# A change to a kernel

A Trainium2 kernel in raw Bass. Each change is traced through the code before it is run; then its result is given, and at the end why.

## The inputs

From the reference program:

~~~python
kernel_name = 'mk_prb_d1_jaxref_r4_0e6463'
~~~

The reference program's inputs, by name, type and shape:

~~~text
L0_attn_x: float32 [4, 2048, 256]
L0_attn_Wq: float32 [256, 256]
L0_attn_Wk: float32 [256, 256]
L0_attn_Wv: float32 [256, 256]
L0_attn_Wo: float32 [256, 256]
L0_ffn_w_gate: float32 [704, 256]
L0_ffn_w_up: float32 [704, 256]
L0_ffn_w_down: float32 [256, 704]
~~~

## The kernel

This version passes the check below. Parts that the changes do not touch are left out, as marked.

~~~python
from contextlib import ExitStack
import numpy as np
import concourse.bass as bass
from concourse import mybir
from concourse.bass import ds
ALU = mybir.AluOpType
ACT = mybir.ActivationFunctionType
F32 = mybir.dt.float32
I32 = mybir.dt.int32
BF16 = mybir.dt.bfloat16
AX = mybir.AxisListType
P = 128
BATCH, SEQ, DIM, HEADS, INNER = 4, 2048, 256, 16, 704
HEAD = DIM // HEADS
KT = DIM // P
GROUP = 512
GT = GROUP // P
TILES = BATCH * SEQ // P
GROUPS = BATCH * SEQ // GROUP
HG = 4
HGS = HEADS // HG
GU = 2 * INNER
IT = -(-INNER // P)
FP4_BLOCK = 16
FP4_DOWN = 1.0 - 2.0 ** -21
LN_EPS = 1e-5
MASK = -3.0e38
PARTS = 3
TERMS_Q = (0, 1, 2, 0, 1, 0)
TERMS_K = (0, 0, 0, 1, 1, 2)
TERMS = len(TERMS_Q)
ROWS = TERMS * HEAD
ROWS_M = ROWS + PARTS
VW = 2 * HEAD
QB = SEQ // GROUP
KB = SEQ // P
ITERS = HGS * BATCH
OUTW = HG * HEAD
OT = GT * OUTW
LEAD = 0.52
TOP_APART, OUT_APART = 6, 3
LAST_TILES = 4
WEIGH_AT = 3
MASK_WEIGHT = 1.5
class Chain:
    def __init__(self, eng, sem):
        self.eng, self.sem, self.base, self.n = eng, sem, 0, 0
    def enter(self, base):
        self.base, self.n = base, 0
    def __call__(self, ins):
        self.n += 1
        ins.then_inc(self.sem, 1)
        self.eng.wait_ge(self.sem, self.base + self.n)
def loop(nc, eng, count):
    return nc.Fori(0, count, engines=[eng.engine], hint_back_edge=True)
def await_on(sp, passed, sem, value):
    sp.wait_ge(sem, value)
    sp.sem_inc(passed, 1)
def fp4(nc, link, src, out, amax, scale, inv, scaled, magic):
    shape = [src.shape[0], src.shape[1] // FP4_BLOCK, FP4_BLOCK]
    def blocks(ap):
        return ap.rearrange("p (n b) -> p n b", b=FP4_BLOCK)
    def spread(ap):
        return ap.unsqueeze(2).broadcast_to(shape)
    link(nc.vector.tensor_reduce(amax, blocks(src), AX.X, ALU.max, apply_absolute_value=True))
    nc.vector.tensor_scalar(scale, amax, 1.0 / 6.0, 1e-12, ALU.mult, ALU.max)
    link(nc.vector.tensor_scalar(inv, amax, 1.0 / (6.0 * FP4_DOWN), 1e-12 / FP4_DOWN, ALU.mult, ALU.max))
    link(nc.vector.reciprocal(inv, inv))
    link(nc.vector.tensor_tensor(blocks(scaled), blocks(src), spread(inv), ALU.mult))
    link(nc.vector.tensor_scalar(magic.bitcast(I32), scaled.bitcast(I32), 0x7FFFFFFF, None, ALU.bitwise_and))
    link(nc.vector.tensor_scalar(magic, magic, 1.25, 2.0 ** 22, ALU.max, ALU.mult))
    link(nc.vector.tensor_tensor(scaled, scaled, magic, ALU.add))
    link(nc.vector.tensor_tensor(scaled, scaled, magic, ALU.subtract))
    return nc.vector.tensor_tensor(blocks(out), blocks(scaled), spread(scale), ALU.mult)
FP4_LINKS = 8
def norm_ffn_qkv(nc, d, x_all, woT, identf):
    with ExitStack() as ctx:
        def sb(name, shape, dtype=F32):
            return ctx.enter_context(nc.sbuf_tensor(name, shape, dtype))
        def sem(name):
            return ctx.enter_context(nc.semaphore(name))
        gu = ctx.enter_context(nc.psum_tensor("gu", [P, 2, 3 * 512], F32))
        misc = ctx.enter_context(nc.psum_tensor("misc", [P, 2, 512], F32))
# ... lines 84 to 141 left out
        sp_passed = sem("sp_passed1")
        block = ctx.enter_context(nc.Block())
        GU_ROWS = slice(0, 6), slice(6, GU // P)
        HALF = GT // 2
        ahead = [("x", 0), ("x", 1)] + [("qk", f) for f in range(4)]
        lead = [(*job, 0) for job in ahead] + [("v", 0, 0), ("xq", 0, 0), ("xq", 1, 0)]
        def turned_hidden(t):
            return [("h0", t, 0), ("h1", t, 0)]
        def jobs(more):
            step = [("gu", 0, 0), ("gu", 1, 0), ("v", 1, 0), ("v", 2, 0), *turned_hidden(0), ("gu", 2, 0), ("down", 0, 0),
                    *turned_hidden(1), ("gu", 3, 0), ("down", 1, 0), ("v", 3, 0), *turned_hidden(2),
                    ("x", 0, 1), ("x", 1, 1), ("down", 2, 0), ("qk", 0, 1), ("qk", 1, 1), ("qk", 2, 1), ("qk", 3, 1),
                    *turned_hidden(3), ("xq", 0, 1), ("v", 0, 1), ("down", 3, 0), ("xq", 1, 1)]
            return [job for job in step if more or not job[2]]
        def numbered(step):
            return {job: n for n, job in enumerate(job for job in step if job[0] != "gu")}
        LEAD = len(lead)
        job_no = {None: numbered(lead), True: numbered(jobs(True)), False: numbered(jobs(False))}
        BANK_JOBS = len(job_no[True]) // 2
        assert len(job_no[True]) % 2 == 0
        def bank_use(g, more, job):
            n = job_no[more][job]
            if more is None:
                return n % 2, n // 2
            return (LEAD + n) % 2, g * BANK_JOBS + (LEAD + n) // 2
        w_jobs = [("gu", k, r) for k in range(KT) for r in (0, 4, 8)] + [("down", i, 0) for i in (0, 2, 4, 5)]
        def wait_full(eng, g, more, job):
            bank, uses = bank_use(g, more, job)
            eng.wait_ge(bank_full[bank], uses + 1)
        def wait_taken(eng, g, more, job):
            bank, uses = bank_use(g, more, job)
            eng.wait_ge(bank_free[bank], uses + 2)
        @block.sync
        def _(sp):
            xr = d["x"].rearrange("(t p) k -> p t k", p=P)
            wr = d["w_gu"].rearrange("(r p) k -> p r k", p=P)
            sp.dma_start(x_all[:, 0:GT, :], xr[:, 0:GT, :]).then_inc(x_first, 16)
            for n, rows in enumerate(GU_ROWS):
                sp.dma_start(wgu_raw[:, rows, :], wr[:, rows, :]).then_inc(gu_loaded[n], 16)
            sp.dma_start(wd_raw[:], d["w_down"].rearrange("(r p) k -> p r k", p=P)).then_inc(w_loaded, 16)
            sp.dma_start(identf[:], d["identf"]).then_inc(w_loaded, 16)
            sp.dma_start(wqkvT[:], d["wqkvT"].rearrange("(t p) n -> p t n", p=P)).then_inc(w_loaded, 16)
            sp.dma_start(woT[:], d["woT"].rearrange("(t p) n -> p t n", p=P)).then_inc(w_loaded, 16)
            for g in range(1, GROUPS):
                sp.dma_start(x_all[:, g * GT:(g + 1) * GT, :], xr[:, g * GT:(g + 1) * GT, :]).then_inc(x_loaded, 16)
            def group(g, more):
                await_on(sp, sp_passed, turned_ready, g + 1)
                sp.dma_start(cs[:, 0, :], d["cos"][:, ds(g * GROUP, GROUP)]).then_inc(cs_loaded, 16)
                sp.dma_start(cs[:, 1, :], d["sin"][:, ds(g * GROUP, GROUP)]).then_inc(cs_loaded, 16)
                for p, (ready, start) in enumerate(((part1_ready, 0), (part2_ready, 0), (part3_ready, 1))):
                    await_on(sp, sp_passed, ready, g + 1 + start)
                    for f in range(4):
                        first = HEAD // 2 * (f % 2)
                        dst = d["qkp"][p, f // 2, :, ds(g, 1), first:first + HEAD // 2].rearrange(
                            "h g e a c -> h (g e a) c")
                        sp.dma_start(dst, parts[:, p, f, :]).then_inc(parts_stored, 16)
                for t in (GT - 2, GT - 1):
                    wait_taken(sp, g, more, ("v", t, 0))
                    sp.sem_inc(sp_passed, 1)
                sp.dma_start(d["vscr"][:, ds(g, 1)].rearrange("h g p c -> p (h g) c"),
                             vt[:].rearrange("p h t a b -> p h (t a b)")).then_inc(v_stored, 16)
            with sp.Fori(0, GROUPS - 1) as g:
                group(g, True)
            group(GROUPS - 1, False)
            await_on(sp, sp_passed, parts_stored, GROUPS * PARTS * 4 * 16 + 1)
            await_on(sp, sp_passed, v_stored, GROUPS * 16 + 1)
        @block.tensor
        def _(pe):
            pe.wait_ge(w_loaded, 4 * 16)
            for n, (kind, a, r0) in enumerate(w_jobs):
                if n >= 2:
                    pe.wait_ge(w_taken[n % 2], n // 2)
                pe.wait_ge(w_quantised, 2 if kind == "gu" else 3)
                if kind == "gu":
                    for r in range(r0, min(r0 + 4, GU // P)):
                        mm = nc.tensor.transpose(misc[:, n % 2, (r - r0) * P:(r - r0 + 1) * P],
                                                 wgu_raw[:, r, a * P:(a + 1) * P], identf[:])
                else:
                    for i in ((a, a + 1) if a < 4 else (a,)):
                        w = min(P, INNER - i * P)
                        for k in range(KT):
                            c = (i - a) * DIM + k * P
                            mm = nc.tensor.transpose(misc[0:w, n % 2, c:c + P], wd_raw[:, k, i * P:i * P + w], identf[:])
                mm.then_inc(w_turned, 1)
            pe.wait_ge(w_taken[0], len(w_jobs) // 2)
            pe.wait_ge(w_taken[1], len(w_jobs) // 2)
            pe.wait_ge(pads_set, 2)
            def job(g, more, kind, t, ahead):
                group = ahead if g is None else g + ahead
                if kind == "gu":
# ... lines 232 to 234 left out
                    for c0 in range(0, GU, 512):
                        w = min(512, GU - c0)
                        for k in range(KT):
                            mm = nc.tensor.matmul(gu[:, t % 2, c0:c0 + w], xT[:, KT + k, t * P:(t + 1) * P],
                                                  wguT[:, k, c0:c0 + w], start=(k == 0), stop=(k == KT - 1))
                    mm.then_inc(gu_full, 1)
                    return
                b, uses = bank_use(g, more, (kind, t, ahead))
# ... lines 243 to 272 left out
                else:
                    for i in range(IT):
                        mm = nc.tensor.matmul(bank[:, 0:DIM], hT[:, t % 2, i, :], wdT[:, i, :],
                                              start=(i == 0), stop=(i == IT - 1))
                mm.then_inc(bank_full[b], 1)
            for kind, t, ahead in lead:
                job(None, None, kind, t, ahead)
            wait_taken(pe, None, None, ("xq", 0, 0))
            with pe.Fori(0, GROUPS - 1) as g:
                for kind, t, ahead in jobs(True):
# ... lines 283 to 285 left out
        @block.scalar
        def _(act):
            def norm(g, t):
                nc.scalar.activation(xn[:, t, :], x_all[:, ds(g * GT + t, 1), :].rearrange("p a b -> p (a b)"),
                                     ACT.Identity, scale=rstd[:, ds(g * GT + t, 1)],
                                     bias=nmr[:, ds(g * GT + t, 1)]).then_inc(xn_ready, 1)
            def deviation(tiles, done):
                act.wait_ge(var_ready, done)
                nc.scalar.activation(std[:, tiles], var[:, tiles], ACT.Sqrt).then_inc(std_ready, 1)
            deviation(slice(0, GT), 1)
            act.wait_ge(ln_ready, 1)
            for t in range(GT):
                norm(0, t)
            for n, (kind, a, r0) in enumerate(w_jobs):
                act.wait_ge(w_turned, n + 1)
                if kind == "gu":
                    w = min(4, GU // P - r0) * P
# ... lines 303 to 309 left out
            def take(g, more, kind, t, ahead):
                group = ahead if g is None else g + ahead
                bank = misc[:, bank_use(g, more, (kind, t, ahead))[0], :]
                wait_full(act, g, more, (kind, t, ahead))
                if kind in ("x", "xq"):
                    k0 = 0 if kind == "x" else KT
                    dst = xT[:, k0:k0 + KT, t * HALF * P:(t + 1) * HALF * P]
                    src = bank.rearrange("p (k c) -> p k c", c=HALF * P)
                elif kind == "qk":
                    if t == 0:
                        act.wait_ge(rest_ready, group + 1)
                    dst, src = raw[:, t, :], bank
                elif kind == "v":
                    if t == 0:
                        act.wait_ge(v_stored, group * 16 + 1)
                    dst = vt[:, :, t, :, 0:HEAD]
                    src = bank[:, 0:DIM].rearrange("p (g h e) -> p g h e", g=HGS, h=HG)
# ... lines 327 to 332 left out
            def group(g, more):
                for kind, t, ahead in jobs(more):
                    if kind == "gu":
                        act.wait_ge(gu_full, g * GT + t + 1)
                        nc.scalar.activation(silu[:, t % 2, :], gu[:, t % 2, 0:INNER], ACT.Silu).then_inc(silu_ready, 1)
                        if t == 1 and more:
                            act.wait_ge(ln_ready, 2)
                            for u in range(GT):
                                norm(g + 1, u)
                    elif kind != "down":
                        take(g, more, kind, t, ahead)
                    if (kind, t) == ("h1", 0):
                        act.wait_ge(rope_ready, g + 2)
                        act.wait_ge(parts_stored, g * (PARTS * 4 * 16) + 1)
                        nc.scalar.copy(parts[:, 0, :, :], raw[:]).then_inc(part1_ready, 1)
                    if (kind, t) == ("h1", 1):
                        act.wait_ge(rest_ready, g + 2)
                        nc.scalar.copy(parts[:, 1, :, :], turned[:]).then_inc(part2_ready, 1)
            for kind, t, ahead in lead:
# ... lines 352 to 356 left out
        @block.gpsimd
        def _(pool):
            nc.gpsimd.memset(vt[:], 1.0).then_inc(pads_set, 1)
            for s, n in ((bank_free[0], 1), (bank_free[1], 1), (gu_free, 2), (turned_ready, 1), (rope_ready, 1),
                         (rest_ready, 1), (part3_ready, 1), (parts_stored, 1), (v_stored, 1)):
                pool.sem_inc(s, n)
        @block.vector
        def _(dve):
            link = Chain(dve, dve_chain)
            nc.vector.memset(wdT[64:P, IT - 1, :], 0.0)
            nc.vector.memset(hq[:, :, INNER:IT * P], 0.0).then_inc(pads_set, 1)
            def quantise_w(piece, done):
                w = piece.shape[1]
                b = w // FP4_BLOCK
                room = [a.rearrange("p a b -> p (a b)")[:, 0:w] for a in (raw, turned)]
                fp4(nc, link, piece, piece, amax[:, 0:b], scale[:, 0:b], inv[:, 0:b], *room).then_inc(w_quantised, 1)
                dve.wait_ge(w_quantised, done)
            def variances(tiles):
                at = slice(tiles.start, tiles.stop)
# ... lines 376 to 386 left out
                nc.vector.tensor_tensor(v, v, sd, ALU.add).then_inc(var_ready, 1)
            def reciprocals(tiles, done):
                m, sd, v, r, n = (a[:, tiles.start:tiles.stop] for a in (mean, std, var, rstd, nmr))
                dve.wait_ge(std_ready, done)
                link(nc.vector.reciprocal(r, sd))
                link(nc.vector.tensor_tensor(n, r, r, ALU.mult))
                link(nc.vector.tensor_tensor(n, n, v, ALU.mult))
                link(nc.vector.tensor_scalar(n, n, -0.5, 1.5, ALU.mult, ALU.add))
                link(nc.vector.tensor_tensor(r, r, n, ALU.mult))
                nc.vector.scalar_tensor_tensor(out=n, in0=m, scalar=-1.0, in1=r, op0=ALU.mult,
                                               op1=ALU.mult).then_inc(ln_ready, 1)
# ... lines 398 to 405 left out
            quantise_w(wd_raw[:].rearrange("p k i -> p (k i)"), 3)
            def quantise_x(g, half, before=None):
                dve.wait_ge(xn_ready, g * GT + HALF * (half + 1))
                if before is not None and half:
                    wait_full(dve, before - 1, True, ("xq", 1, 1))
                w = HALF * DIM
                b = w // FP4_BLOCK
                src, dst = (a[:, half * HALF:(half + 1) * HALF, :].rearrange("p t k -> p (t k)") for a in (xn, xq))
                fp4(nc, link, src, dst, amax[:, 0:b], scale[:, 0:b], inv[:, 0:b], scaled[:, 0:w],
                    magic[:, 0:w]).then_inc(xq_ready, 1)
            LOW, HIGH = slice(0, 4, 2), slice(1, 4, 2)
            def spread(c, n):
                return cs[:, c, :].unsqueeze(1).broadcast_to([P, n, GROUP])
            def rope_products(g, more):
                before, ahead = (None, 0) if more is None else (g - 1, 1)
                wait_taken(dve, before, more, ("qk", 2, ahead))
                wait_taken(dve, before, more, ("qk", 3, ahead))
                dve.wait_ge(part3_ready, g + 1)
                dve.wait_ge(cs_loaded, g * 32 + 32)
                nc.vector.tensor_tensor(turned[:, LOW, :], raw[:, HIGH, :], spread(1, 2), ALU.mult)
                link(nc.vector.tensor_tensor(turned[:, HIGH, :], raw[:, LOW, :], spread(1, 2), ALU.mult))
                nc.vector.tensor_tensor(raw[:], raw[:], spread(0, 4), ALU.mult).then_inc(turned_ready, 1)
            def rope_sums(g):
                dve.wait_ge(turned_ready, g + 2)
                nc.vector.tensor_tensor(raw[:, LOW, :], raw[:, LOW, :], turned[:, LOW, :], ALU.subtract)
                nc.vector.tensor_tensor(raw[:, HIGH, :], raw[:, HIGH, :], turned[:, HIGH, :],
                                        ALU.add).then_inc(rope_ready, 1)
            def second_rest(g):
                dve.wait_ge(part1_ready, g + 1)
                nc.vector.tensor_tensor(turned[:], raw[:], parts[:, 0, :, :], ALU.subtract).then_inc(rest_ready, 1)
            def third_part(g):
                dve.wait_ge(part2_ready, g + 1)
                nc.vector.tensor_tensor(parts[:, 2, :, :], turned[:], parts[:, 1, :, :],
                                        ALU.subtract).then_inc(part3_ready, 1)
            def hidden(g, more, t):
                dve.wait_ge(silu_ready, g * GT + t + 1)
                nc.vector.tensor_tensor(hid[:], silu[:, t % 2, :], gu[:, t % 2, INNER:GU], ALU.mult).then_inc(gu_free, 1)
                dve.wait_ge(gu_free, g * GT + t + 3)
                if t >= 2:
                    wait_full(dve, g, more, ("h1", t - 2, 0))
                b = INNER // FP4_BLOCK
                fp4(nc, link, hid[:], hq[:, t % 2, 0:INNER], amax[:, 0:b], scale[:, 0:b], inv[:, 0:b],
                    scaled[:, 0:INNER], magic[:, 0:INNER]).then_inc(hq_ready, 1)
            def add_down(g, more, t):
                b, _ = bank_use(g, more, ("down", t, 0))
                wait_full(dve, g, more, ("down", t, 0))
                xt = x_all[:, ds(g * GT + t, 1), :].rearrange("p a b -> p (a b)")
                nc.vector.tensor_tensor(xt, misc[:, b, 0:DIM], xt, ALU.add).then_inc(bank_free[b], 1)
# ... lines 454 to 461 left out
            def group(g, more):
# ... lines 463 to 477 left out
                add_down(g, more, 3)
                assert link.n == (per_group if more else per_group - 2 * FP4_LINKS - 1)
            with dve.Fori(0, GROUPS - 1) as g:
                group(g, True)
            group(GROUPS - 1, False)
def attention_plan():
    tiles, n = [], 0
    for qb in range(QB):
        for j in range(GT):
            for c in range(qb):
                for h in range(HG):
                    tiles.append(("tile", n, qb, j, c, h, 1, GROUP))
                    n += 1
            heads = (4, 2, 1, 1)[j]
            for h in range(0, HG, heads):
                tiles.append(("tile", n, qb, j, qb, h, heads, (j + 1) * P))
                n += 1
        tiles.append(("top", qb))
    def cost(e):
        if e[0] != "tile":
            return 0
        return e[6] * e[7] + 64 * (e[6] if e[4] == e[2] else 1)
    all_cost, first, spent = sum(cost(e) for e in tiles), 0, 0
    while spent < LEAD * all_cost:
        spent += cost(tiles[first])
        first += 1
    events = [(*t, 0) for t in tiles[first:]] + [(*t, 1) for t in tiles[:first]]
    steps = [(qb, kb, kb - 4 * qb if kb >= 4 * qb else None) for qb in range(QB) for kb in range(4 * qb + 4)]
    weight = [GT if j is None else GT - j + MASK_WEIGHT for _, _, j in steps]
    total, done = sum(weight), 0
    plan, rows, at, spent, apart, due = [], [], 0, 0, 0, {}
    def next_tile():
        nonlocal at, spent, apart
        e = events[at]
        plan.append(e)
        at += 1
        spent += cost(e)
        if e[0] == "top":
            rows.append(("row", *e[1:]))
            apart = max(apart, TOP_APART)
        elif apart:
            apart -= 1
        elif rows:
            plan.append(rows.pop(0))
    for n, (qb, kb, j) in enumerate(steps):
        units = [[("scores", HG * n + h, n, qb, kb, j)] for h in range(HG)]
        if n:
            units.insert(WEIGH_AT, [("weigh", n - 1, *steps[n - 1])])
        if kb == 0 and n:
            due[n + 1] = ("out", qb - 1)
        for u, unit in enumerate(units):
            plan += unit
            if n in due and u == len(units) - 1:
                plan.append(due[n])
                apart = max(apart, OUT_APART)
            upto = all_cost * (done + weight[n] * (u + 1) / len(units)) / total
            while at < len(events) - LAST_TILES and spent + cost(events[at]) / 2 <= upto:
                next_tile()
        done += weight[n]
    while at < len(events) - LAST_TILES // 2:
        next_tile()
    plan.append(("weigh", n, *steps[n]))
    while at < len(events):
        next_tile()
    plan += rows
    plan.append(("out", QB - 1))
    for qb in range(QB):
        start = next(n for n, e in enumerate(plan) if e[0] == "scores" and e[3] == qb)
        assert all((n < start) == (not e[2]) for n, e in enumerate(plan) if e[0] == "row" and e[1] == qb)
    return plan, len(steps)
def ring_places(plan, more):
    uses = [e for e in plan if e[0] in ("tile", "row", "out") and (more or e[0] == "out" or not e[-1])]
    return {e: n for n, e in enumerate(uses)}
def slot_free(it, n, per_iteration, slots):
    if n >= slots:
        return it * per_iteration + n + 1
    last = max(m for m in range(per_iteration - slots, per_iteration) if m % slots == n)
    return it * per_iteration + last - per_iteration + 1 + slots
def attention(nc, d, identf):
    plan, STEPS = attention_plan()
    HEAD_STEPS = HG * STEPS
    SCORE_SLOTS, TILE_SLOTS, PROB_SLOTS = 3, 4, 2 * HG
    ROW_COLS, ROW_LANDS = HG * PARTS * GT, HG * 16
    ahead_places = {e: n for n, e in enumerate(e for e in plan if e[0] in ("tile", "row") and e[-1])}
    places = {more: ring_places(plan, more) for more in (True, False)}
    AHEAD_USES, USES = len(ahead_places), len(places[True])
    assert USES % TILE_SLOTS == 0
    last_step = {e[2]: e[1] for e in plan if e[0] == "weigh"}
    block_tiles = {qb: [e[1] for e in plan if e[0] == "tile" and e[2] == qb] for qb in range(QB)}
    first_tile = {qb: min(n) for qb, n in block_tiles.items()}
    last_tile = {qb: next(e for e in plan if e[0] == "tile" and e[1] == max(n)) for qb, n in block_tiles.items()}
    def place(it, more, e):
        if it is None:
            return ahead_places[e], ahead_places[e] % TILE_SLOTS
        n = AHEAD_USES + places[more][e]
        return it * USES + n, n % TILE_SLOTS
    with ExitStack() as ctx:
        def sb(name, shape, dtype=F32):
            return ctx.enter_context(nc.sbuf_tensor(name, shape, dtype))
        def sem(name):
            return ctx.enter_context(nc.semaphore(name))
        score = ctx.enter_context(nc.psum_tensor("score", [P, SCORE_SLOTS, GROUP], F32))
        acc = ctx.enter_context(nc.psum_tensor("acc", [P, GROUP], F32))
        tile = ctx.enter_context(nc.psum_tensor("tile", [P, TILE_SLOTS, GROUP], F32))
        qs = [sb(f"qs{i}", [P, HG, SEQ], BF16) for i in range(2)]
        ks = [sb(f"ks{i}", [P, HG, SEQ], BF16) for i in range(2)]
        vs = [sb(f"vs{i}", [P, QB, GT, HG, VW]) for i in range(2)]
        prob = sb("prob", [P, PROB_SLOTS, GROUP])
        top = sb("top", [P, GT, HG, QB])
        topm = sb("topm", [P, GT * HG])
        rest = sb("rest", [P, GT * HG])
        top_parts = sb("top_parts", [P, QB, P], BF16)
        row = sb("row", [ROW_COLS, QB, P], BF16)
        acc_sb = sb("acc_sb", [P, GROUP])
        recip = sb("recip", [P, GT * HG])
        ot = sb("ot", [P, 2, GT * HG, HEAD])
        identb = sb("identb", [P, P], BF16)
        maskb = sb("maskb", [P, P], BF16)
        mask = sb("mask", [P, GROUP])
        mask_loaded = sem("mask_loaded")
        consts_ready = sem("consts_ready")
        q_loaded = [[sem(f"q_loaded{i}_{c}") for c in range(QB)] for i in range(2)]
        k_loaded = [[sem(f"k_loaded{i}_{c}") for c in range(QB)] for i in range(2)]
        v_loaded = [sem("v_loaded0"), sem("v_loaded1")]
        scores_ready = sem("scores_ready")
        probs_ready = sem("probs_ready")
        pv_done = sem("pv_done")
        acc_taken = sem("acc_taken")
        tile_full = sem("tile_full")
        tile_taken = sem("tile_taken")
        dve_passed = sem("dve_passed")
        row_landed = [sem(f"row_landed{c}") for c in range(QB)]
        dve_links = sem("dve_links")
        top_ready = sem("top_ready")
        out_stored = [sem("out_stored0"), sem("out_stored1")]
        sp_passed = sem("sp_passed2")
        block = ctx.enter_context(nc.Block())
        @block.sync
        def _(sp):
            sp.dma_start(mask[:], d["mask"]).then_inc(mask_loaded, 16)
            def stack(buf, which, terms, it, c, loaded):
                for n, part in enumerate(terms):
                    src = d["qkp"][part, which].rearrange("h g e a c -> (h g) e a c")[ds(it * QB + c, 1)]
                    sp.dma_start(buf[n * HEAD:(n + 1) * HEAD, :, c * GROUP:(c + 1) * GROUP],
                                 src.rearrange("a e h c -> (a e) h c")).then_inc(loaded, 16)
            def v_load(par, it):
                src = d["vscr"].rearrange("h g p c -> (h g) p c")[ds(it * QB, QB)]
                sp.dma_start(vs[par][:].rearrange("p g t h e -> p g (t h e)"),
                             src.rearrange("g p c -> p g c")).then_inc(v_loaded[par], 16)
            for it in range(2):
                for c in range(QB):
                    stack(qs[it], 0, TERMS_Q, it, c, q_loaded[it][c])
                    stack(ks[it], 1, TERMS_K, it, c, k_loaded[it][c])
                v_load(it, it)
            def store(it, more, e):
                n, _ = place(it, more, e)
                qb = e[1]
                await_on(sp, sp_passed, tile_taken, n + 1 + TILE_SLOTS)
                dst = d["oscr"].rearrange("h g p c -> (h g) p c")[ds(it * QB + qb, 1)]
                sp.dma_start(dst.rearrange("a p c -> (a p) c"),
                             ot[:, qb % 2].rearrange("p t e -> p (t e)")).then_inc(out_stored[qb % 2], 16)
            def place_row(it, par, more, e):
                n, _ = place(it, more, e)
                await_on(sp, sp_passed, tile_taken, n + 1 + TILE_SLOTS)
                qb = e[1]
                for h in range(HG):
                    sp.dma_start(qs[par][ROWS:ROWS_M, h, qb * GROUP:(qb + 1) * GROUP],
                                 row[h * PARTS * GT:(h + 1) * PARTS * GT, qb, :]).then_inc(row_landed[qb], 16)
            for e in plan:
                if e[0] == "row" and e[-1]:
                    place_row(None, 0, None, e)
            def iteration(it, par, more):
                last = QB - 1
                for e in plan:
                    if e[0] == "row" and (more or not e[-1]):
                        place_row(it, (par + e[-1]) % 2, more, e)
                    elif e[0] == "out":
                        store(it, more, e)
                    elif e[0] == "scores" and e[1] % HG == HG - 1 and more is True:
                        n, qb, kb = e[2:5]
                        if n == last_step[qb]:
                            await_on(sp, sp_passed, scores_ready, it * HEAD_STEPS + HG * (n + 1))
                            stack(qs[par], 0, TERMS_Q, it + 2, qb, q_loaded[par][qb])
                        if qb == last and kb % GT == GT - 1:
                            await_on(sp, sp_passed, scores_ready, it * HEAD_STEPS + HG * (n + 1))
                            stack(ks[par], 1, TERMS_K, it + 2, kb // GT, k_loaded[par][kb // GT])
                if more is True:
                    await_on(sp, sp_passed, pv_done, it * STEPS + STEPS + 2)
                    v_load(par, it + 2)
            with loop(nc, sp, ITERS // 2 - 1) as i:
                iteration(i * 2, 0, True)
                iteration(i * 2 + 1, 1, True)
            iteration(ITERS - 2, 0, 1)
            iteration(ITERS - 1, 1, False)
            await_on(sp, sp_passed, out_stored[0], ITERS * QB // 2 * 16 + 1)
            await_on(sp, sp_passed, out_stored[1], ITERS * QB // 2 * 16 + 1)
        @block.tensor
        def _(pe):
            pe.wait_ge(consts_ready, 5)
            def tile_slot(it, more, e):
                n, slot = place(it, more, e)
                pe.wait_ge(tile_taken, n + 1)
                return tile[:, slot, :]
            def max_tile(it, more, i, par, e):
                _, n, qb, j, c, h0, heads, width, _ = e
                if first_tile[qb] == n:
                    pe.wait_ge(q_loaded[par][qb], i * (TERMS * 16) + TERMS * 16)
                    pe.wait_ge(k_loaded[par][qb], i * (TERMS * 16) + TERMS * 16)
                bank = tile_slot(it, more, e)
                q0, k0 = (GT * qb + j) * P, c * GROUP
                for h in range(heads):
                    mm = nc.tensor.matmul(bank[:, h * width:(h + 1) * width],
                                          qs[par][0:ROWS, h0 + h, q0:q0 + P], ks[par][0:ROWS, h0 + h, k0:k0 + width],
                                          start=(h == 0), stop=True, skip_group_check=True)
                mm.then_inc(tile_full, 1)
            def max_row(it, more, at, e):
                pe.wait_ge(top_ready, at * QB + e[1] + 1)
                bank = tile_slot(it, more, e)
                nc.tensor.matmul(bank[:, 0:P], top_parts[:, e[1], :], identb[:],
                                 start=True, stop=True).then_inc(tile_full, 1)
            def scores(it, par, e):
                _, k, n, qb, kb, j = e
                h = k % HG
                if kb == 0 and h == 0:
                    pe.wait_ge(row_landed[qb], it * ROW_LANDS + ROW_LANDS)
                off = 0 if j is None else j * P
                width = GROUP - off
                pe.wait_ge(probs_ready, slot_free(it, k, HEAD_STEPS, SCORE_SLOTS))
                bank = score[:, k % SCORE_SLOTS, :]
                mm = nc.tensor.matmul(bank[:, 0:width], ks[par][0:ROWS_M, h, kb * P:(kb + 1) * P],
                                      qs[par][0:ROWS_M, h, qb * GROUP + off:(qb + 1) * GROUP],
                                      start=True, stop=True)
                if j is not None:
                    mm = nc.tensor.matmul(bank[:, 0:P], maskb[:], identb[:], start=False, stop=True,
                                          skip_group_check=True)
                mm.then_inc(scores_ready, 1)
            def weigh(it, i, par, e):
                _, n, qb, kb, j = e
                if n == 0:
                    pe.wait_ge(v_loaded[par], i * 16 + 16)
                if kb == 0:
                    pe.wait_ge(acc_taken, it * QB + qb + 1)
                pe.wait_ge(probs_ready, it * HEAD_STEPS + HG * (n + 1) + SCORE_SLOTS)
                off = 0 if j is None else j * P
                for h in range(HG):
                    mm = nc.tensor.matmul(acc[h * VW:(h + 1) * VW, off:GROUP], vs[par][:, kb // GT, kb % GT, h, :],
                                          prob[:, (HG * n + h) % PROB_SLOTS, 0:GROUP - off],
                                          start=(kb == 0), stop=True, skip_group_check=True)
                mm.then_inc(pv_done, 1)
            def out_turn(it, more, e):
                pe.wait_ge(acc_taken, it * QB + e[1] + 2)
                bank = tile_slot(it, more, e)
                for t in range(GT):
                    mm = nc.tensor.transpose(bank[:, t * P:(t + 1) * P], acc_sb[:, t * P:(t + 1) * P], identf[:])
                mm.then_inc(tile_full, 1)
            for e in plan:
                if e[0] == "tile" and e[-1]:
                    max_tile(None, None, 0, 0, e)
                elif e[0] == "row" and e[-1]:
                    max_row(None, None, 0, e)
            def iteration(it, i, par, more):
                for e in plan:
                    if e[0] == "scores":
                        scores(it, par, e)
                    elif e[0] == "weigh":
                        weigh(it, i, par, e)
                    elif e[0] == "out":
                        out_turn(it, more, e)
                    elif e[0] == "tile" and (more or not e[-1]):
                        max_tile(it, more, i + (par + e[-1]) // 2, (par + e[-1]) % 2, e)
                    elif e[0] == "row" and (more or not e[-1]):
                        max_row(it, more, it + e[-1], e)
            with loop(nc, pe, ITERS // 2 - 1) as i:
                iteration(i * 2, i, 0, True)
                iteration(i * 2 + 1, i, 1, True)
            iteration(ITERS - 2, ITERS // 2 - 1, 0, True)
            iteration(ITERS - 1, ITERS // 2 - 1, 1, False)
        @block.scalar
        def _(act):
            def exponentials(it, e):
                _, k, n, qb, kb, j = e
                width = GROUP if j is None else GROUP - j * P
                if k % HG == 0:
                    act.wait_ge(pv_done, it * STEPS + n + 1)
                act.wait_ge(scores_ready, it * HEAD_STEPS + k + 1)
                nc.scalar.activation(prob[:, k % PROB_SLOTS, 0:width], score[:, k % SCORE_SLOTS, 0:width],
                                     ACT.Exp, scale=HEAD ** -0.5).then_inc(probs_ready, 1)
            def take_acc(it, e):
                act.wait_ge(pv_done, it * STEPS + e[1] + 1 + 2)
                nc.scalar.copy(acc_sb[:], acc[:]).then_inc(acc_taken, 1)
            def iteration(it):
                for e in plan:
                    if e[0] == "scores":
                        exponentials(it, e)
                    elif e[0] == "weigh" and e[1] == last_step[e[2]]:
                        take_acc(it, e)
            with loop(nc, act, ITERS) as it:
                iteration(it)
        @block.gpsimd
        def _(pool):
            for s, n in ((probs_ready, SCORE_SLOTS), (pv_done, 2), (acc_taken, 1), (tile_taken, TILE_SLOTS),
                         (out_stored[0], 1), (out_stored[1], 1)):
                pool.sem_inc(s, n)
            for par in range(2):
                nc.gpsimd.memset(ks[par][ROWS:P, :, :], 1.0).then_inc(consts_ready, 1)
        @block.vector
        def _(dve):
            link = Chain(dve, dve_links)
            TOP_LINKS, OUT_LINKS = 4 * QB, QB
            nc.vector.memset(top_parts[:, :, ROW_COLS:P], 0.0).then_inc(consts_ready, 1)
            nc.vector.tensor_copy(identb[:], identf[:]).then_inc(consts_ready, 1)
            dve.wait_ge(mask_loaded, 16)
            nc.vector.tensor_copy(maskb[:], mask[:, GROUP - P:GROUP]).then_inc(consts_ready, 1)
            def tile_bank(it, more, e):
                n, slot = place(it, more, e)
                dve.wait_ge(tile_full, n + 1)
                return tile[:, slot, :]
            def reduce_tile(it, more, e):
                _, _, qb, j, c, h0, heads, width, _ = e
                bank = tile_bank(it, more, e)
                if c < qb:
                    nc.vector.tensor_reduce(top[:, j, h0, c:c + 1], bank, AX.X, ALU.max).then_inc(tile_taken, 1)
                    return
                dve.sem_inc(dve_passed, 1)
                for h in range(heads):
                    head = bank[:, h * width:(h + 1) * width]
                    last = nc.vector.tensor_tensor_reduce(
                        out=head, in0=head, in1=mask[:, GROUP - width:GROUP],
                        scale=1.0, scalar=MASK, op0=ALU.add, op1=ALU.max, accum_out=top[:, j, h0 + h, c:c + 1])
                last.then_inc(tile_taken, 1)
            def maxima(it, more, qb):
                n, _ = place(it, more, last_tile[qb])
                dve.wait_ge(tile_taken, n + 1 + TILE_SLOTS)
                part = top_parts[:, qb, 0:ROW_COLS].rearrange("q (h p j) -> q j h p", p=PARTS, j=GT)
                m, r = (a[:].rearrange("p (j h) -> p j h", h=HG) for a in (topm, rest))
                link(nc.vector.tensor_reduce(topm[:], top[:, :, :, 0:qb + 1].rearrange("p j h c -> p (j h) c"),
                                             AX.X, ALU.max, negate=True))
                link(nc.vector.tensor_copy(part[:, :, :, 0], m))
                link(nc.vector.tensor_tensor(r, m, part[:, :, :, 0], ALU.subtract))
                link(nc.vector.tensor_copy(part[:, :, :, 1], r))
                nc.vector.tensor_tensor(part[:, :, :, 2], r, part[:, :, :, 1], ALU.subtract).then_inc(top_ready, 1)
            def take_row(it, more, e):
                nc.vector.tensor_copy(row[:, e[1], :], tile_bank(it, more, e)[0:ROW_COLS, 0:P]).then_inc(tile_taken, 1)
            def normalise(it, more, e):
                qb = e[1]
                dve.wait_ge(tile_taken, place(it, more, e)[0] + TILE_SLOTS)
                sums = tile_bank(it, more, e).rearrange("p (t e) -> p t e", e=VW)
                link(nc.vector.reciprocal(recip[:], sums[:, :, HEAD]))
                dve.wait_ge(out_stored[qb % 2], it * (QB // 2 * 16) + qb // 2 * 16 + 1)
                nc.vector.tensor_tensor(ot[:, qb % 2], sums[:, :, 0:HEAD],
                                        recip[:].unsqueeze(2).broadcast_to([P, GT * HG, HEAD]),
                                        ALU.mult).then_inc(tile_taken, 1)
            for e in plan:
                if e[0] == "tile" and e[-1]:
# ... lines 832 to 837 left out
            def iteration(it, more):
                link.enter(it * (TOP_LINKS + OUT_LINKS) + links_ahead)
                for e in plan:
                    if e[0] == "out":
                        normalise(it, more, e)
                    elif e[0] == "tile" and (more or not e[-1]):
                        reduce_tile(it, more, e)
                    elif e[0] == "top" and (more or not e[-1]):
                        maxima(it, more, e[1])
                    elif e[0] == "row" and (more or not e[-1]):
                        take_row(it, more, e)
                assert link.n == OUT_LINKS + TOP_LINKS - links_ahead * (not more)
# ... lines 850 to 854 left out
def out_projection(nc, d, x_all, woT, identf, out):
    PAIR = 2 * GT
    with ExitStack() as ctx:
        def sb(name, shape, dtype=F32):
            return ctx.enter_context(nc.sbuf_tensor(name, shape, dtype))
        def sem(name):
            return ctx.enter_context(nc.semaphore(name))
        turned = ctx.enter_context(nc.psum_tensor("o_turned", [P, 2, 512], F32))
        prod = ctx.enter_context(nc.psum_tensor("o_prod", [P, 2, 512], F32))
# ... lines 864 to 872 left out
        sp_passed = sem("sp_passed3")
        block = ctx.enter_context(nc.Block())
        @block.sync
        def _(sp):
            rows = out.rearrange("(g t p) k -> g p t k", t=GT, p=P)
            def load(g, par):
                for h in range(HGS):
                    src = d["oscr"][h, ds(g, 1)].rearrange("a p (t e) -> p (a t) e", e=OUTW)
                    sp.dma_start(att[par][:, :, h * OUTW:(h + 1) * OUTW], src).then_inc(att_loaded[par], 16)
            load(0, 0)
            load(1, 1)
            def pair(i, more):
                for par in range(2):
                    if more:
                        await_on(sp, sp_passed, turn_full, i * PAIR + GT * (par + 1) + 2)
                        load(i * 2 + 2 + par, par)
                    await_on(sp, sp_passed, prod_taken, i * PAIR + GT * (par + 1) + 2)
                    sp.dma_start(rows[ds(i * 2 + par, 1)].rearrange("a p t k -> p (a t) k"), y[par][:]
                                 ).then_inc(y_stored[par], 16)
            with sp.Fori(0, GROUPS // 2 - 1) as i:
                pair(i, True)
            pair(GROUPS // 2 - 1, False)
            await_on(sp, sp_passed, y_stored[0], GROUPS // 2 * 16 + 1)
            await_on(sp, sp_passed, y_stored[1], GROUPS // 2 * 16 + 1)
        @block.tensor
        def _(pe):
            def turn(i, t):
                par = t // GT
                if t % GT == 0:
                    pe.wait_ge(att_loaded[par], i * (16 * HGS) + 16 * HGS)
                pe.wait_ge(turn_taken, i * PAIR + t + 1)
                for k in range(KT):
                    mm = nc.tensor.transpose(turned[:, t % 2, k * P:(k + 1) * P],
                                             att[par][:, t % GT, k * P:(k + 1) * P], identf[:])
                mm.then_inc(turn_full, 1)
            def project(i, t):
                pe.wait_ge(turn_taken, i * PAIR + t + 1 + 2)
                pe.wait_ge(prod_taken, i * PAIR + t + 1)
                for k in range(KT):
                    mm = nc.tensor.matmul(prod[:, t % 2, 0:DIM], attT[:, t % 2, k * P:(k + 1) * P], woT[:, k, :],
                                          start=(k == 0), stop=(k == KT - 1))
                mm.then_inc(prod_full, 1)
            with pe.Fori(0, GROUPS // 2) as i:
                for t in range(PAIR):
                    turn(i, t)
                    if t:
                        project(i, t - 1)
                project(i, PAIR - 1)
        @block.scalar
        def _(act):
            with act.Fori(0, GROUPS // 2) as i:
                for t in range(PAIR):
                    act.wait_ge(turn_full, i * PAIR + t + 1 + 2)
                    act.wait_ge(prod_full, i * PAIR + t + 1)
                    nc.scalar.copy(attT[:, t % 2, :], turned[:, t % 2, 0:DIM]).then_inc(turn_taken, 1)
        @block.gpsimd
        def _(pool):
            for s, n in ((turn_full, 2), (turn_taken, 2), (prod_full, 2), (prod_taken, 2), (y_stored[0], 1),
                         (y_stored[1], 1)):
                pool.sem_inc(s, n)
        @block.vector
        def _(dve):
            with dve.Fori(0, GROUPS // 2) as i:
                for t in range(PAIR):
                    par = t // GT
                    if t % GT == 0:
                        dve.wait_ge(y_stored[par], i * 16 + 1)
                    dve.wait_ge(prod_full, i * PAIR + t + 1 + 2)
                    nc.vector.tensor_tensor(y[par][:, t % GT, :], prod[:, t % 2, 0:DIM],
                                            x_all[:, ds(i * PAIR + t, 1), :].rearrange("p a b -> p (a b)"),
                                            ALU.add).then_inc(prod_taken, 1)
def program(nc, d, out):
    d["qkp"] = nc.dram_tensor("qkp", [PARTS, 2, HGS, GROUPS, HEAD, HG, GROUP], BF16).ap()
    d["vscr"] = nc.dram_tensor("vscr", [HGS, GROUPS, P, GT * HG * VW], F32).ap()
    d["oscr"] = nc.dram_tensor("oscr", [HGS, GROUPS, P, OT], F32).ap()
    with nc.sbuf_tensor("x_all", [P, TILES, DIM], F32) as x_all, nc.sbuf_tensor("woT_sb", [P, KT, DIM], F32) as woT, \
            nc.sbuf_tensor("identf_sb", [P, P], F32) as identf:
        norm_ffn_qkv(nc, d, x_all, woT, identf)
        attention(nc, d, identf)
        out_projection(nc, d, x_all, woT, identf, out)
def constants():
    half = HEAD // 2
    inv_freq = (1.0 / np.float32(10000.0) ** (np.arange(half, dtype=np.float32) / np.float32(half))).astype(np.float32)
    angle = (np.arange(SEQ, dtype=np.float32)[:, None] * inv_freq[None, :]).astype(np.float32)
    freq = np.arange(P) % (HG * half) // HG
    cos = np.cos(angle).astype(np.float32).T[freq]
    sin = np.sin(angle).astype(np.float32).T[freq]
    row, col = np.indices((P, P))
    mask = np.concatenate([np.zeros((P, GROUP - P)), np.where(col <= row, 0.0, MASK)], axis=1).astype(np.float32)
    return {"cos": np.tile(cos, (1, BATCH)), "sin": np.tile(sin, (1, BATCH)).astype(np.float32), "mask": mask,
            "identf": np.eye(P, dtype=np.float32)}
def halves(w):
    half = HEAD // 2
    return np.asarray(w).reshape(HGS, HG, 2, half, DIM).transpose(2, 0, 3, 1, 4).reshape(DIM, DIM).T
def kernel(L0_attn_x, L0_attn_Wq, L0_attn_Wk, L0_attn_Wv, L0_attn_Wo, L0_ffn_w_gate, L0_ffn_w_up, L0_ffn_w_down):
# ... lines 968 to 979 left out
    d = {k: nc.dram_tensor(f"in_{k}", v.shape, mybir.dt.from_np(v.dtype), kind="ExternalInput").ap()
         for k, v in a.items()}
    out = nc.dram_tensor("out", (BATCH * SEQ, DIM), F32, kind="ExternalOutput").ap()
# ... lines 983 to 986 left out
~~~

## The check

Each version is built for the chip and then run in the instruction-level simulator with its race detector on. The run must end, and the outputs must be finite and agree with the reference within bounds. A version can fail by a data race, a semaphore race, a deadlock, NaN or inf, wrong values, a read of memory that it has not written, or a refusal by the build. The simulator fills memory that was never written with NaN and refuses most reads of bytes that still belong to an earlier tile. The race detector takes semaphore waits and drains, with what follows from them, as order. Queue order serves between TensorE's matmuls and transposes, except in the row-tile case below; on another engine it does not order a compute instruction's write after an earlier compute instruction's read, whatever the distance. It also counts as data races, when nothing orders them, two engines on one PSUM bank and 32-partition quadrant, reads included; two matmuls from different row tiles of one tiling mode into one bank and quadrant; and two Pool instructions in which different Q7 cores both read or both write the same 16 partitions, the cores being counted from each operand's start partition. A wait on an engine's compute instruction covers its earlier compute instructions. Most reads of SBUF or PSUM bytes last written under another tensor's name are refused, padding included.

## Change 1, to the kernel above

~~~diff
--- before.py
+++ after.py
@@ -40,8 +40,8 @@
 LEAD = 0.52
 TOP_APART, OUT_APART = 6, 3
 LAST_TILES = 4
-WEIGH_AT = 3
-MASK_WEIGHT = 1.5
+WEIGH_BEHIND = 5
+MASK_WEIGHT = 0.5
 class Chain:
     def __init__(self, eng, sem):
         self.eng, self.sem, self.base, self.n = eng, sem, 0, 0
@@ -520,11 +520,15 @@
         elif rows:
             plan.append(rows.pop(0))
     for n, (qb, kb, j) in enumerate(steps):
-        units = [[("scores", HG * n + h, n, qb, kb, j)] for h in range(HG)]
-        if n:
-            units.insert(WEIGH_AT, [("weigh", n - 1, *steps[n - 1])])
+        units = []
+        for h in range(HG):
+            units.append([("scores", HG * n + h, n, qb, kb, j)])
+            past = HG * n + h + 1 - WEIGH_BEHIND
+            if past >= HG and past % HG == 0:
+                m = past // HG - 1
+                units.append([("weigh", m, *steps[m])])
         if kb == 0 and n:
-            due[n + 1] = ("out", qb - 1)
+            due[n + 2] = ("out", qb - 1)
         for u, unit in enumerate(units):
             plan += unit
             if n in due and u == len(units) - 1:
@@ -536,7 +540,7 @@
         done += weight[n]
     while at < len(events) - LAST_TILES // 2:
         next_tile()
-    plan.append(("weigh", n, *steps[n]))
+    plan += [("weigh", m, *steps[m]) for m in range((HG * (n + 1) - WEIGH_BEHIND) // HG, n + 1)]
     while at < len(events):
         next_tile()
     plan += rows
@@ -556,7 +560,11 @@
 def attention(nc, d, identf):
     plan, STEPS = attention_plan()
     HEAD_STEPS = HG * STEPS
-    SCORE_SLOTS, TILE_SLOTS, PROB_SLOTS = 3, 4, 2 * HG
+    SCORE_SLOTS, TILE_SLOTS, PROB_STEPS = 3, 4, 4
+    PROB_SLOTS = PROB_STEPS * HG
+    assert STEPS % PROB_STEPS == 0
+    diagonal = [n for n, _, _, j in ((e[2], *e[3:]) for e in plan if e[0] == "scores" and e[1] % HG == 0) if j is not None]
+    MASKED = HG * len(diagonal)
     ROW_COLS, ROW_LANDS = HG * PARTS * GT, HG * 16
     ahead_places = {e: n for n, e in enumerate(e for e in plan if e[0] in ("tile", "row") and e[-1])}
     places = {more: ring_places(plan, more) for more in (True, False)}
@@ -592,7 +600,6 @@
         recip = sb("recip", [P, GT * HG])
         ot = sb("ot", [P, 2, GT * HG, HEAD])
         identb = sb("identb", [P, P], BF16)
-        maskb = sb("maskb", [P, P], BF16)
         mask = sb("mask", [P, GROUP])
         mask_loaded = sem("mask_loaded")
         consts_ready = sem("consts_ready")
@@ -601,6 +608,7 @@
         v_loaded = [sem("v_loaded0"), sem("v_loaded1")]
         scores_ready = sem("scores_ready")
         probs_ready = sem("probs_ready")
+        masked = sem("masked")
         pv_done = sem("pv_done")
         acc_taken = sem("acc_taken")
         tile_full = sem("tile_full")
@@ -662,7 +670,7 @@
                             await_on(sp, sp_passed, scores_ready, it * HEAD_STEPS + HG * (n + 1))
                             stack(ks[par], 1, TERMS_K, it + 2, kb // GT, k_loaded[par][kb // GT])
                 if more is True:
-                    await_on(sp, sp_passed, pv_done, it * STEPS + STEPS + 2)
+                    await_on(sp, sp_passed, pv_done, it * STEPS + STEPS + PROB_STEPS)
                     v_load(par, it + 2)
             with loop(nc, sp, ITERS // 2 - 1) as i:
                 iteration(i * 2, 0, True)
@@ -673,7 +681,7 @@
             await_on(sp, sp_passed, out_stored[1], ITERS * QB // 2 * 16 + 1)
         @block.tensor
         def _(pe):
-            pe.wait_ge(consts_ready, 5)
+            pe.wait_ge(consts_ready, 4)
             def tile_slot(it, more, e):
                 n, slot = place(it, more, e)
                 pe.wait_ge(tile_taken, n + 1)
@@ -707,9 +715,6 @@
                 mm = nc.tensor.matmul(bank[:, 0:width], ks[par][0:ROWS_M, h, kb * P:(kb + 1) * P],
                                       qs[par][0:ROWS_M, h, qb * GROUP + off:(qb + 1) * GROUP],
                                       start=True, stop=True)
-                if j is not None:
-                    mm = nc.tensor.matmul(bank[:, 0:P], maskb[:], identb[:], start=False, stop=True,
-                                          skip_group_check=True)
                 mm.then_inc(scores_ready, 1)
             def weigh(it, i, par, e):
                 _, n, qb, kb, j = e
@@ -717,7 +722,10 @@
                     pe.wait_ge(v_loaded[par], i * 16 + 16)
                 if kb == 0:
                     pe.wait_ge(acc_taken, it * QB + qb + 1)
-                pe.wait_ge(probs_ready, it * HEAD_STEPS + HG * (n + 1) + SCORE_SLOTS)
+                if j is None:
+                    pe.wait_ge(probs_ready, it * HEAD_STEPS + HG * (n + 1) + SCORE_SLOTS)
+                else:
+                    pe.wait_ge(masked, it * MASKED + HG * (diagonal.index(n) + 1))
                 off = 0 if j is None else j * P
                 for h in range(HG):
                     mm = nc.tensor.matmul(acc[h * VW:(h + 1) * VW, off:GROUP], vs[par][:, kb // GT, kb % GT, h, :],
@@ -763,7 +771,7 @@
                 nc.scalar.activation(prob[:, k % PROB_SLOTS, 0:width], score[:, k % SCORE_SLOTS, 0:width],
                                      ACT.Exp, scale=HEAD ** -0.5).then_inc(probs_ready, 1)
             def take_acc(it, e):
-                act.wait_ge(pv_done, it * STEPS + e[1] + 1 + 2)
+                act.wait_ge(pv_done, it * STEPS + e[1] + 1 + PROB_STEPS)
                 nc.scalar.copy(acc_sb[:], acc[:]).then_inc(acc_taken, 1)
             def iteration(it):
                 for e in plan:
@@ -775,11 +783,21 @@
                 iteration(it)
         @block.gpsimd
         def _(pool):
-            for s, n in ((probs_ready, SCORE_SLOTS), (pv_done, 2), (acc_taken, 1), (tile_taken, TILE_SLOTS),
+            for s, n in ((probs_ready, SCORE_SLOTS), (pv_done, PROB_STEPS), (acc_taken, 1), (tile_taken, TILE_SLOTS),
                          (out_stored[0], 1), (out_stored[1], 1)):
                 pool.sem_inc(s, n)
             for par in range(2):
                 nc.gpsimd.memset(ks[par][ROWS:P, :, :], 1.0).then_inc(consts_ready, 1)
+            def mask_probs(it, e):
+                _, k, n, qb, kb, j = e
+                pool.wait_ge(probs_ready, it * HEAD_STEPS + k + 1 + SCORE_SLOTS)
+                block = prob[:, k % PROB_SLOTS, 0:P]
+                nc.gpsimd.affine_select(block, block, pattern=[[1, P]], compare_op=ALU.is_ge, fill=0.0, base=0,
+                                        channel_multiplier=-1).then_inc(masked, 1)
+            with loop(nc, pool, ITERS) as it:
+                for e in plan:
+                    if e[0] == "scores" and e[5] is not None:
+                        mask_probs(it, e)
         @block.vector
         def _(dve):
             link = Chain(dve, dve_links)
@@ -787,7 +805,6 @@
             nc.vector.memset(top_parts[:, :, ROW_COLS:P], 0.0).then_inc(consts_ready, 1)
             nc.vector.tensor_copy(identb[:], identf[:]).then_inc(consts_ready, 1)
             dve.wait_ge(mask_loaded, 16)
-            nc.vector.tensor_copy(maskb[:], mask[:, GROUP - P:GROUP]).then_inc(consts_ready, 1)
             def tile_bank(it, more, e):
                 n, slot = place(it, more, e)
                 dve.wait_ge(tile_full, n + 1)
~~~

### Trace

1. The diff by hunk, facts only.
 - Constants: `WEIGH_AT` becomes `WEIGH_BEHIND = 5`; `MASK_WEIGHT` goes from 1.5 to 0.5.
 - Plan: `weigh` entries are placed by a `past` count, `out` is due at `n + 2`, and the tail appends several weighs.
 - Sizes: `PROB_SLOTS` goes from 8 to 16; `diagonal` and `MASKED` are new.
 - `maskb`, its DVE copy and its matmul are removed; `consts_ready` wait goes from 5 to 4.
 - Semaphore `masked` is new; `weigh` waits on it for diagonal steps.
 - `pv_done` offset goes from 2 to 4 in `v_load`, `take_acc` and the Pool's initial increment.
 - Pool gains `mask_probs`, an in-place `affine_select` on `prob[:, slot, 0:P]`, in a loop of ITERS.

2. Weigh positions. STEPS = 4+8+12+16 = 40. `past = 4n+h-4` is a multiple of 4 only at h = 0, so weigh m = n-2 follows scores (n, head 0). First trip: n = 2 gives weigh 0. Middle: n = 20 gives weigh 18. Last: n = 39 gives weigh 37. The tail is `range(155 // 4, 40)` = 38, 39. Every step is weighed once, in order.

3. Does the plan still meet its assert about rows? Tile costs by qb are 6144, 15360, 24576, 33792, total 79872. The lead stops at 42048, inside qb 2, row block j = 3. Flag-0 work is 4032 for qb 2 and then 33792, ending at fraction 0.474. Step weights now total 12+28+44+60 = 144, so scores of qb 1, 2, 3 begin at 0.083, 0.278, 0.583. Row 2 follows its top (0.050) by seven tiles, near 0.10, before 0.278. Row 3 follows 0.474 by seven qb-0 tiles of cost 3840, near 0.522, before 0.583. Rows 0 and 1 with flag 1 come after 0.55 and 0.74, later than their starts 0 and 0.083. The outs fall at n = 6, 14, 26 and do not hold those rows. The assert holds. Uses are 140 tiles + 4 rows + 4 outs = 148, divisible by 4.

4. SBUF, since `prob` grows by 16 KiB. x_all 65536, woT 2048, identf 512, qs 32768, ks 32768, vs 16384, prob 32768, top/topm/rest/recip about 448, top_parts and row 2048, acc_sb 2048, ot 2048, identb 256, mask 2048. The total is about 191680 bytes against about 212,800 usable. It fits. PSUM stays 3+1+4 = 8 banks.

5. Can ACT overwrite a `prob` slot early? Head 0 of step n waits `pv_done >= it*40+n+1`. With the initial 4, that means n-3 weighs of this iteration, through weigh n-4, the previous user of those four slots. For n = 0, it = 1: the wait is 41, so 37 weighs, 0..36; step 36 used slots 144%16 = 0..3. 40 % 4 = 0 keeps the slots aligned. A diagonal weigh n-4 had itself waited for its masks, so the Pool's writes are covered through PE.

6. Does a diagonal weigh read finished data? Pool waits `probs_ready >= it*160+k+4`, that is the initial 3 plus exponentials 0..k. PE waits `masked >= it*64+4*(index+1)`. The list `diagonal` has 16 steps, so MASKED = 64 and the Pool makes 64 increments per iteration. For it = 0, n = 0: 4. For n = 11 (index 7): 32. For n = 39, it = 15: 960+64 = 1024, the exact total. Columns beyond P, written only by ACT, are ordered for PE through the Pool's wait. Non-diagonal steps have no Pool write and keep the `probs_ready` wait.

7. Is the mask the right triangle? The scores matmul has `ks` as stationary operand, so partitions are keys and columns are queries. On a diagonal step, column c is query `qb*512+j*128+c` and partition p is key `(4qb+j)*128+p`. The pattern value is c-p, kept where >= 0, which is key <= query. The removed `maskb` carried the same triangle. The weigh reads `0:GROUP-off`, starting at the same block.

8. Does exp see harmful values now? Masked keys reach `ACT.Exp` unmasked, with a row maximum taken over allowed keys only. A scaled difference above about 88 would give inf in `prob`, before the fill replaces it. Nothing printed shows inputs of that size: x is normalised, and weights of ordinary scale give scaled scores of a few units. The input distribution is not shown, so a small risk stays. Ordinary finite values are selected away and not multiplied.

9. Pool core rule. `memset(ks[par][ROWS:P])` starts at partition 96, so cores 0 and 1 write 96..127, while `affine_select` uses cores 6 and 7 there. Are they ordered? PE's `consts_ready >= 4` requires both memsets; scores, exp and `probs_ready` follow, and the Pool waits on that before its first select. Ordered. The selects all start at partition 0, so each core reads and writes its own partitions. The operand is SBUF, which matters because the Trainium skill's PSUM page bars GpSimd from PSUM.

10. The count 4: two Pool memsets, the `top_parts` memset and the `identb` copy. The removed increment was the fifth. `mask` is still awaited by DVE before its reduces, and `identb` is still used by `max_row`.

11. Accumulator and outs. `take_acc` for qb 0 (step 3) waits `pv_done >= 3+1+4 = 8`, four weighs. It sits in ACT's order after exp (5, head 0); weigh 3 needs only step 3's masks, so nothing circles. Weigh 4 (kb = 0) waits `acc_taken >= 2`, so PE does not write the bank under ACT's read. Out 0 follows step 6 and waits `acc_taken >= 2`. The next `take_acc` waits for weigh 11, placed at step 13, after out 0 in PE order. Out 3 precedes the next iteration's weigh 3.

12. Can the longer delay deadlock? ACT at step n needs weigh n-4, which PE issues after scores (n-2, 0). Of the exps, those scores need only the ones three slots back. Weighs 38 and 39 need masks whose exps need weighs 34 and 35. Tile slots and SP follow the same plan order; SP's end wait `it*40+44` is met by weigh 39, and the next iteration's `vs` buffer was loaded one iteration before.

13. Initial increments: `pv_done` waits of 1..4 are met by the Pool's single increment of 4. Weigh 0 depends on exps that waited for it, so no PE increment can come instead. `masked` has Pool alone as its source.

14. Reloads: `ks` blocks reload from step 27, after all flag-0 tiles (ended before step 24); `scores_ready` covers earlier PE reads. The diagonal score's increment now sits on its only matmul.

15. Weighing: the riskiest new access is the in-place Pool select on `prob`, closed by `pe.wait_ge(masked, it * MASKED + HG * (diagonal.index(n) + 1))` and by the `pv_done` wait before reuse. What remains is exp overflow on unmasked scores and the unseen `affine_select` builder details. The forecast is a pass.

Verdict before the run: it passes the check (chance of passing: 86 in 100).

### Result

The version produced NaN or inf.

~~~text
NonfiniteError: dt.float32@score_set:[[1536, 128], [1, 512]]_acted has 35 nonfinite elements, 0.05340576171875%
~~~

## Trying a fix

Step 8 found this overflow but weighed it small. The 35 nonfinite elements are 0.0534 percent of the results of a 128 by 512 `ACT.Exp` on `score_set`; 1536 is three slots' stride. Without the `maskb` matmul, future keys exceed the allowed-key maximum. They need a finite bound before `ACT.Exp`.

~~~diff
--- before.py
+++ after.py
@@ -610,4 +610,5 @@
         probs_ready = sem("probs_ready")
         masked = sem("masked")
+        capped = sem("capped")
         pv_done = sem("pv_done")
         acc_taken = sem("acc_taken")
@@ -768,5 +769,8 @@
                 if k % HG == 0:
                     act.wait_ge(pv_done, it * STEPS + n + 1)
-                act.wait_ge(scores_ready, it * HEAD_STEPS + k + 1)
+                if j is None:
+                    act.wait_ge(scores_ready, it * HEAD_STEPS + k + 1)
+                else:
+                    act.wait_ge(capped, it * MASKED + HG * diagonal.index(n) + k % HG + 1)
                 nc.scalar.activation(prob[:, k % PROB_SLOTS, 0:width], score[:, k % SCORE_SLOTS, 0:width],
                                      ACT.Exp, scale=HEAD ** -0.5).then_inc(probs_ready, 1)
@@ -836,4 +840,9 @@
             def take_row(it, more, e):
                 nc.vector.tensor_copy(row[:, e[1], :], tile_bank(it, more, e)[0:ROW_COLS, 0:P]).then_inc(tile_taken, 1)
+            def cap_scores(it, e):
+                k = e[1]
+                dve.wait_ge(scores_ready, it * HEAD_STEPS + k + 1)
+                head = score[:, k % SCORE_SLOTS, 0:P]
+                nc.vector.tensor_scalar(head, head, 256.0, None, ALU.min).then_inc(capped, 1)
             def normalise(it, more, e):
                 qb = e[1]
@@ -858,4 +867,6 @@
                     if e[0] == "out":
                         normalise(it, more, e)
+                    elif e[0] == "scores" and e[5] is not None:
+                        cap_scores(it, e)
                     elif e[0] == "tile" and (more or not e[-1]):
                         reduce_tile(it, more, e)
~~~

The cap of 256 times 0.25 bounds the exponent at 64, which is finite, and allowed scores lie near or below zero, so they stay unchanged. Pool still writes the zeros. PE, DVE, ACT and PE follow each other on the bank through `scores_ready`, `capped` and `probs_ready`; `capped` gains 64 per iteration. All waits follow plan order, so a deadlock is unlikely. The unseen loop around the Vector `iteration` and the untested select remain small risks. Chance of passing: 85 in 100.

The patched version passed the check.

The run confirms that bounding the first 128 columns before `ACT.Exp` removes the nonfinite result, and that the waits on `capped` hold; the patched version was not run on a chip. The patch cures the fault and keeps the Pool mask and the later weighs. It gives up the direct PE to ACT handoff on diagonal steps. That the left-out Vector loop passes `it` as needed was a guess.

## Why change 1 failed

The rule that decides the case is the safe softmax bound: every score that reaches the exponential must be bounded so that its scaled excess over the subtracted value stays below about 88.7. The subtracted maximum gives that bound only for the scores that it covers. The maximum sent through `row` is reduced with `mask`, so it bounds only allowed keys. Before the change, the `maskb` matmul protected `ACT.Exp` by adding -3.0e38 to the forbidden scores. With a scale of 0.25, fp32 overflows once the raw excess passes about 355.

On a chip, every such overflow lies in the block that the Pool overwrites before `weigh`, so harm is unlikely if the select discards the old value. Not run.

The trace in hindsight. Step 8 reached the place and dismissed it: "weights of ordinary scale give scaled scores of a few units". No printed line gives that scale. With unit-scale weights, for example, a normalised row of `DIM` = 256 gives q and k entries near 16. A dot product over 16 entries then has a spread near 1024, or 256 after the 0.25 scale, far above 88.7. The inputs may well be milder than that, but the printed code did not rule overflow out.

The step also rested on the fill: "Ordinary finite values are selected away". The check lists NaN or inf as a failure of its own, beside the rule that the outputs be finite, so removal after Exp could not answer it. The printed code showed that the bound was lost: `mask` still entered `top`, but no longer entered `score`. The patched version supplies a bound there again, with `ALU.min`.

Step 7 proved the right triangle, which says nothing about the intermediate value. Step 15 named the overflow as remaining, yet the forecast was a pass at 86.

To carry over. When a softmax mask moves from before the exponential to after it, check whether the subtracted maximum still bounds the masked scores. If it covers only allowed keys, treat overflow as open unless the masked scores are bounded in another way, by a cap or by a known input scale.
